# Expert loop of the attention plus mixture-of-experts kernel: fewer semaphore waits on the Scalar and Vector engines, and ten answer buffers instead of five

A Trainium2 kernel in raw Bass, reviewed for correctness before it was run.

## The reference

~~~python
import numpy as np
import jax
import jax.numpy as jnp
def _softmax(x, axis=-1):
    return jax.nn.softmax(x, axis=axis)
def _gelu(x):
    return jax.nn.gelu(x, approximate=True)
def _silu(x):
    return jax.nn.silu(x)
def _sigmoid(x):
    return jax.nn.sigmoid(x)
def _layernorm(x, axis=-1, eps=1e-05):
    m = jnp.mean(x, axis=axis, keepdims=True)
    v = jnp.var(x, axis=axis, keepdims=True)
    return (x - m) / jnp.sqrt(v + eps)
def _scatter_add(tgt, idx, src, axis=0):
    return tgt.at[idx].add(src)
def _segment_sum(src, seg, n):
    return jax.ops.segment_sum(src, seg, n)
kernel_name = 'mk_xattn_ffn_d1_seqx_r8_f5a9f1'
def setup_inputs(seed: int=0):
    np.random.seed(seed)
    _w = jnp.asarray
    def _rec_inputs():
        import jax
        import jax.numpy as jnp
        _rk = jax.random.key(seed)
        x = 0.0002417 + 0.9998 * jax.random.normal(jax.random.fold_in(_rk, 1), (16, 256, 128), jnp.float32)
        _lenS = 256 - jax.random.randint(jax.random.fold_in(_rk, 7), (16,), 0, max(1, 256 // 4) + 1, jnp.int32)
        _lenS2 = 64 - jax.random.randint(jax.random.fold_in(_rk, 8), (16,), 0, max(1, 64 // 4) + 1, jnp.int32)
        _ctx_1024P = jax.random.normal(jax.random.fold_in(_rk, 11), (16, 16, 128), jnp.float32)
        _ctx_1024c = jax.random.dirichlet(jax.random.fold_in(_rk, 511), 0.3 * jnp.ones((16,), jnp.float32), (16, 64))
        _ctx_1024t = jnp.einsum('bsk,bkd->bsd', _ctx_1024c, _ctx_1024P)
        _ctx_1024t = _ctx_1024t * jax.lax.rsqrt(jnp.mean(jnp.square(_ctx_1024t)) + 1e-12) * 0.953939
        ctx_1024 = 7.22013e-05 + 1.00017 * (_ctx_1024t + 0.3 * jax.random.normal(jax.random.fold_in(_rk, 611), (16, 64, 128), jnp.float32))
        return (x, ctx_1024)
    x, ctx_1024 = _rec_inputs()
    def _L0_xattn_setup():
        import jax, jax.numpy as jnp
        import numpy as np
        D_MODEL = 128
        B, S = (4, 256)
        key = jax.random.key(seed)
        ks = jax.random.split(key, 10)
        s = 1.0 / np.sqrt(D_MODEL)
        return {'k': jax.random.normal(ks[0], (B, S, D_MODEL), jnp.float32), 'v': jax.random.normal(ks[1], (B, S, D_MODEL), jnp.float32), 'q': jax.random.normal(ks[2], (B, S, D_MODEL), jnp.float32), 'Wk': jax.random.normal(ks[3], (D_MODEL, D_MODEL), jnp.float32) * s, 'Wv': jax.random.normal(ks[4], (D_MODEL, D_MODEL), jnp.float32) * s, 'bv': jnp.zeros((D_MODEL,), jnp.float32), 'Wq': jax.random.normal(ks[5], (D_MODEL, D_MODEL), jnp.float32) * s, 'bq': jnp.zeros((D_MODEL,), jnp.float32), 'Wo': jax.random.normal(ks[6], (D_MODEL, D_MODEL), jnp.float32) * s, 'bo': jnp.zeros((D_MODEL,), jnp.float32)}
    _L0_xattn_all = _L0_xattn_setup()
    _L0_xattn_in = {k: v for k, v in _L0_xattn_all.items() if k in ('Wk', 'Wv', 'bv', 'Wq', 'bq', 'Wo', 'bo')}
    del _L0_xattn_all
    def _L0_ffn_setup():
        import jax, jax.numpy as jnp
        import numpy as np
        E = 8
        K = 2
        D = 128
        F = 512
        EPS = 1e-05
        def _layernorm(h, g, b):
            mu = h.mean(axis=-1, keepdims=True)
            var = ((h - mu) ** 2).mean(axis=-1, keepdims=True)
            return (h - mu) * jax.lax.rsqrt(var + EPS) * g[:, None, :] + b[:, None, :]
        key = jax.random.key(seed)
        ks = jax.random.split(key, 8)
        B, S = (2, 256)
        x = jax.random.normal(ks[0], (B, S, D), dtype=jnp.float32)
        Wr = jax.random.normal(ks[1], (D, E), dtype=jnp.float32) / np.sqrt(D)
        br = jnp.zeros((E,), dtype=jnp.float32)
        W1 = jax.random.normal(ks[2], (E, D, F), dtype=jnp.float32) / np.sqrt(D)
        b1 = jnp.zeros((E, F), dtype=jnp.float32)
        g1 = jnp.ones((E, F), dtype=jnp.float32)
        be1 = jnp.zeros((E, F), dtype=jnp.float32)
        W2 = jax.random.normal(ks[3], (E, F, D), dtype=jnp.float32) / np.sqrt(F)
        b2 = jnp.zeros((E, D), dtype=jnp.float32)
        g2 = jnp.ones((E, D), dtype=jnp.float32)
        be2 = jnp.zeros((E, D), dtype=jnp.float32)
        return {'x': x, 'Wr': Wr, 'br': br, 'W1': W1, 'b1': b1, 'g1': g1, 'be1': be1, 'W2': W2, 'b2': b2, 'g2': g2, 'be2': be2}
    _L0_ffn_all = _L0_ffn_setup()
    _L0_ffn_in = {k: v for k, v in _L0_ffn_all.items() if k in ('Wr', 'br', 'W1', 'b1', 'g1', 'be1', 'W2', 'b2', 'g2', 'be2')}
    del _L0_ffn_all
    return {'x': x, 'ctx_1024': ctx_1024, 'L0_xattn_Wk': _L0_xattn_in['Wk'], 'L0_xattn_Wv': _L0_xattn_in['Wv'], 'L0_xattn_bv': _L0_xattn_in['bv'], 'L0_xattn_Wq': _L0_xattn_in['Wq'], 'L0_xattn_bq': _L0_xattn_in['bq'], 'L0_xattn_Wo': _L0_xattn_in['Wo'], 'L0_xattn_bo': _L0_xattn_in['bo'], 'L0_ffn_Wr': _L0_ffn_in['Wr'], 'L0_ffn_br': _L0_ffn_in['br'], 'L0_ffn_W1': _L0_ffn_in['W1'], 'L0_ffn_b1': _L0_ffn_in['b1'], 'L0_ffn_g1': _L0_ffn_in['g1'], 'L0_ffn_be1': _L0_ffn_in['be1'], 'L0_ffn_W2': _L0_ffn_in['W2'], 'L0_ffn_b2': _L0_ffn_in['b2'], 'L0_ffn_g2': _L0_ffn_in['g2'], 'L0_ffn_be2': _L0_ffn_in['be2']}
def reference(x, ctx_1024, L0_xattn_Wk, L0_xattn_Wv, L0_xattn_bv, L0_xattn_Wq, L0_xattn_bq, L0_xattn_Wo, L0_xattn_bo, L0_ffn_Wr, L0_ffn_br, L0_ffn_W1, L0_ffn_b1, L0_ffn_g1, L0_ffn_be1, L0_ffn_W2, L0_ffn_b2, L0_ffn_g2, L0_ffn_be2):
    import jax
    import jax.numpy as jnp
    def _L0_xattn_ref(k, v, q, Wk, Wv, bv, Wq, bq, Wo, bo):
        import jax, jax.numpy as jnp
        import numpy as np
        D_MODEL = 128
        B, S = (4, 256)
        kp = jnp.einsum('bsd,ed->bse', k, Wk)
        vp = jnp.einsum('bsd,ed->bse', v, Wv) + bv
        qp = jnp.einsum('bsd,ed->bse', q, Wq) + bq
        scale = 1.0 / jnp.sqrt(jnp.float32(kp.shape[-1]))
        scores = jnp.einsum('bqd,bkd->bqk', qp, kp) * scale
        probs = jax.nn.softmax(scores, axis=-1)
        ctx = jnp.einsum('bqk,bkd->bqd', probs, vp)
        return jnp.einsum('bqd,ed->bqe', ctx, Wo) + bo
    def _L0_ffn_ref(x, Wr, br, W1, b1, g1, be1, W2, b2, g2, be2):
        import jax, jax.numpy as jnp
        import numpy as np
        E = 8
        K = 2
        D = 128
        F = 512
        EPS = 1e-05
        def _layernorm(h, g, b):
            mu = h.mean(axis=-1, keepdims=True)
            var = ((h - mu) ** 2).mean(axis=-1, keepdims=True)
            return (h - mu) * jax.lax.rsqrt(var + EPS) * g[:, None, :] + b[:, None, :]
        B, S, _ = x.shape
        xt = x.reshape(-1, D)
        logits = xt @ Wr + br
        p = jax.nn.softmax(logits, axis=-1)
        probs, idx = jax.lax.top_k(p, K)
        probs = probs / probs.sum(axis=-1, keepdims=True)
        h = jnp.einsum('td,edf->etf', xt, W1) + b1[:, None, :]
        h = _layernorm(jax.nn.relu(h), g1, be1)
        y = jnp.einsum('etf,efd->etd', h, W2) + b2[:, None, :]
        y = _layernorm(jax.nn.relu(y), g2, be2)
        gate = (jax.nn.one_hot(idx, E, dtype=x.dtype) * probs[..., None]).sum(axis=1)
        out = jnp.einsum('te,etd->td', gate, y)
        return out.reshape(B, S, D)
    x = x + _L0_xattn_ref(ctx_1024, ctx_1024, _layernorm(x, axis=-1), L0_xattn_Wk, L0_xattn_Wv, L0_xattn_bv, L0_xattn_Wq, L0_xattn_bq, L0_xattn_Wo, L0_xattn_bo)
    x = x + _L0_ffn_ref(_layernorm(x, axis=-1), L0_ffn_Wr, L0_ffn_br, L0_ffn_W1, L0_ffn_b1, L0_ffn_g1, L0_ffn_be1, L0_ffn_W2, L0_ffn_b2, L0_ffn_g2, L0_ffn_be2)
    return x
_drawn_inputs = setup_inputs
def setup_inputs(seed=0):
    import zlib
    import numpy as np
    out = dict(_drawn_inputs(seed))
    spreads = {'L0_xattn_bv': (0.0, 0.1),
     'L0_xattn_bq': (0.0, 0.1),
     'L0_xattn_bo': (0.0, 0.1),
     'L0_ffn_br': (0.0, 0.1),
     'L0_ffn_b1': (0.0, 0.1),
     'L0_ffn_g1': (1.0, 0.2),
     'L0_ffn_be1': (0.0, 0.1),
     'L0_ffn_b2': (0.0, 0.1),
     'L0_ffn_g2': (1.0, 0.2),
     'L0_ffn_be2': (0.0, 0.1)}
    factors = {}
    for name, (base, spread) in spreads.items():
        noise = np.random.default_rng([zlib.crc32(name.encode()), seed]).standard_normal(out[name].shape)
        drawn = base * np.exp(spread * noise) if base else spread * noise
        out[name] = jnp.asarray(drawn.astype(out[name].dtype))
    for name, factor in factors.items():
        out[name] = (out[name] * factor).astype(out[name].dtype)
    return out
~~~

## The kernel before

This version passed the check below.

Parts that the change does not touch are left out, as marked.

~~~python
import concourse.bass as bass
import numpy as np
from concourse import mybir
from contextlib import ExitStack
F32, F16, BF16, U32, I32 = (mybir.dt.float32, mybir.dt.float16, mybir.dt.bfloat16, mybir.dt.uint32,
                            mybir.dt.int32)
ALU = mybir.AluOpType
ACT = mybir.ActivationFunctionType
AX = mybir.AxisListType
class Count:
    def __init__(self, sem):
        self.sem, self.n = sem, 0
    def up(self, ins):
        ins.then_inc(self.sem, 1)
        self.n += 1
def build(nc, A, out):
    P = 128
    B, S, D = A["x"].shape
    KEYS = A["ctx_1024"].shape[1]
    TOKENS = B * S
    TILES = TOKENS // P
    E, _, F = A["L0_ffn_W1"].shape
    K = 2
    FC = F // P
    GT = 4
    GROUPS = TILES // GT
    EPS = 1e-5
    SCALE = float(D) ** -0.5
    CTX_TILES = B * KEYS // P
    REGION = TOKENS + P
    SLOT_TILES = K * TOKENS // P + E - 1
    SPARE = E - 1
    TRASH = (E + SPARE) * P
    PACK = 8
    PACKS = -(-SLOT_TILES // PACK)
    AHEAD = GROUPS // 2
    WHOLE = -(-(AHEAD * GT * K * P - E * (P - 1)) // P) // PACK * PACK
    W_PACKS = WHOLE // PACK
    LEVELS = GROUPS - AHEAD + 2
    RUNS = LEVELS * E
    D_PACKS = max(W_PACKS, PACKS - W_PACKS)
    BITS = (E - 1).bit_length()
    ROW = 2 * D + 4
    MANTISSA, BIAS, LN2 = 23, 127, 0.6931471805599453
    SC_TOP = (74, 77)
    FIRST = 2 * GT
    assert GT * P == 2 * S and 2 * KEYS == P
    ctx = ExitStack()
    with ctx:
        def sb(name, shape, dt=F32):
            return ctx.enter_context(nc.sbuf_tensor(name, shape, dt))
        def signal(name):
            return ctx.enter_context(nc.semaphore(name))
        bank = [ctx.enter_context(nc.psum_tensor(f"bank{i}", [P, 512], F32)) for i in range(8)]
        slots = nc.dram_tensor("slot_rows", (E * REGION + SPARE * P, ROW), F16).ap()
        slot_words = slots.bitcast(U32)
        w2_sums = nc.dram_tensor("w2_sums", (2, E * D), F32).ap()
        answers = nc.dram_tensor("answers", (TRASH + K * TOKENS, D), F32).ap()
# ... lines 59 to 84 left out
        x2 = sb("x2", [P, TILES, D + E])
        cx = sb("cx", [P, CTX_TILES, D])
        cxT = sb("cxT", [P, CTX_TILES * P])
        w4 = sb("w4", [P, 4, D])
# ... lines 89 to 114 left out
        NB = E * F // P
# ... lines 116 to 146 left out
        prob = sb("prob", [P, GT, KEYS])
        psum_ = sb("psum_", [P, GT])
        rsum = sb("rsum", [P, GT])
        pT = sb("pT", [P, 2, P])
        xt = sb("xt", [P, GT, D])
        lg0 = sb("lg0", [P, GT, E])
        lg = sb("lg", [P, GT, E])
        top = sb("top", [P, TILES, 8])
        topi = sb("topi", [P, GT, 8], U32)
        oh = sb("oh", [P, GROUPS, K, GT, E])
        mask = [sb(f"mask{n}", [P, GT * E], BF16) for n in range(2)]
        pick = sb("pick", [P, K, GT * E])
        pos = sb("pos", [P, 2, K, GT], U32)
        pay = [sb(f"pay{n}", [P, K, GT, ROW], F16) for n in range(2)]
        gd = sb("gd", [P, TILES])
        ge_ = sb("ge_", [P, TILES])
        gs = sb("gs", [P, TILES])
        gate = sb("gate", [P, K, TILES])
        shares = sb("shares", [P, K, GROUPS, GT, E])
        partsT = zero_rows[:, :, :].rearrange("p n r -> p (n r)")[0:2 * GT * E, 0:GROUPS * P].bitcast(F32)
        cnti = sb("cnti", [P, (LEVELS - 1) * E], I32)
        nti = sb("nti", [P, (LEVELS - 1) * E], I32)
        level = sb("level", [P, (LEVELS + 1) * E])
        of_two = sb("of_two", [P, (LEVELS + 1) * E - 1])
        of_four = sb("of_four", [P, (LEVELS + 1) * E - 3])
        whole = level[:, E:2 * E]
        ntri = sb("ntri", [P, E, E])
        ends_at = sb("ends_at", [P, RUNS])
        steps = sb("steps", [P, 2, RUNS])
        ended = sb("ended", [P, RUNS])
        added = sb("added", [P, 2, RUNS])
        place = sb("place", [P, 2, 2])
        row_tab = sb("row_tab", [1, SLOT_TILES], U32)
        packed = sb("packed", [1, PACKS], U32)
        tail = sb("tail", [1, E], U32)
        NX = 11
        NZ = 5
        CH = P + 2
        xsT = [kb_room[:, n * P:(n + 1) * P].bitcast(F16).rearrange("p (h t) -> p h t", h=2) for n in range(NX)]
        NW, NS, LEAD = 12, 8, 2
        words_of = sb("words_of", [P, NW, 2], U32)
        rh = [sb(f"rh{n}", [P, 2 + FC * CH], F16) for n in range(3)]
        vo_all = vo[:, :, :].rearrange("p c d -> p (c d)")
        squares = vo_all[:, 0:2 * P + 1]
        s2, vv = ([sb(f"{name}_{n}", [P, 1]) for n in range(4)] for name in ("s2", "vv"))
        sd, rs = ([sb(f"{name}_{n}", [P, 2]) for n in range(4)] for name in ("sd", "rs"))
        u, ur = ([cxT[:, n * D:(n + 1) * D] for n in range(at, at + 3)] for at in (0, 3))
        rg = [sb(f"rg_{n}", [P, 1]) for n in range(4)]
        st2 = [sb(f"st2_{n}", [P, 6]) for n in range(4)]
        mv2 = [sb(f"mv2_{n}", [P, 2]) for n in range(4)]
        w_ = [cx[:, n, :] for n in range(3)]
        z = [vo_all[:, n * D:(n + 1) * D] for n in range(3, 3 + NZ)]
        w2_flat = w2f[:, :, :].rearrange("p c d -> p (c d)")
        HG = GROUPS // 2
        ya = [t[:, n * GT * D:(n + 1) * GT * D].rearrange("p (i d) -> p i d", i=GT)
              for t in (w1f, w2_flat) for n in range(GROUPS)]
        ya = [ya[K * g:K * g + K] for g in range(GROUPS)]
        H = E // 2
        WK, WQ, WV, WO = (w4[:, q, :] for q in range(4))
        psX, psH, psY = bank[0:2], bank[2:5], bank[5:8]
        N_TAB = PACKS * PACK
        REGION_TILES = REGION // P
        def flat(name):
            return A[name].rearrange("e f -> (e f)")
        def row1(name):
            return A[name].rearrange("(o n) -> o n", o=1)
        def repeat(row, n):
            return row.rearrange("p (a d) -> p a d", a=1).to_broadcast([1, n, row.shape[1]])
        def cols(t, e_):
            return t[:, e_ * F:(e_ + 1) * F]
        def unit(t, n):
            return t[n % FC][:, n // FC * H * P:(n // FC + 1) * H * P].rearrange("p (e f) -> p e f", e=H)
        def unit_in(t, n):
            return t.rearrange("p (e c f) -> p e c f", e=E, c=FC)[:, n // FC * H:(n // FC + 1) * H, n % FC, :]
        def of_chunk(t, c):
            return t.rearrange("p (e c f) -> p e c f", e=E, c=FC)[:, :, c, :]
        LAG1, LAG2 = 2, 4
        def sd1(j):
            return sd[(j + LAG1) % 4][:, 0:1]
        def rs1(j):
            return rs[(j + LAG1) % 4][:, 0:1]
        def sd2(j):
            return sd[(j + LAG2) % 4][:, 1:2]
        def rs2(j):
            return rs[(j + LAG2) % 4][:, 1:2]
        def rooted(p):
            return p - LAG1 + 1
        def rh_own(j, c):
            return rh[j % 3][:, 2 + c * CH:2 + c * CH + P]
        def rh_then_one(j, c):
            return rh[j % 3][:, 2 + c * CH:2 + c * CH + P + 1]
# ... lines 238 to 241 left out
        SHARE_AT = 16
# ... lines 243 to 276 left out
        PE_SETUP = ("wr_mean", "wkq", "ctxT0", "key_col", "wo", "keys0", "key_bias0", "ctxT1", "sdT0", "wvo",
                    "values0", "key_bias1", "keys1", "gains", "sdT1", "values1", "values2")
        ACT_SETUP = ("ctxT0", "key_col", "wo", "keys0", "key_bias0", "sdT0", "ctxT1", "wvo", "vb", "values0",
# ... lines 280 to 304 left out
        s_gm, s_ss, s_ss3, p_tot, s_tot, s_scale, s_w1x = (signal(n) for n in (
            "gains", "square_sums", "gain_square", "pe_totals", "totals", "scale", "w1_less_last"))
        p_rows, s_rows_, st_sums, ld_off, s_c2, p_low, s_low = (signal(n) for n in (
            "pe_w2_rows", "w2_rows", "w2_sums", "ld_offset", "c2", "pe_low", "low_copied"))
# ... lines 309 to 312 left out
        s_place, p_place, s_tab = (signal(n) for n in ("places", "pe_places", "tables"))
        p_h, s_rh, s_rl, p_y, s_hsum, s_s2, s_vv, s_std1, s_u, s_ur, s_st2, s_ag2, s_std2, s_w, \
            s_rs, s_z = (signal(n) for n in (
                "pe_h", "r_hi", "r_lo", "pe_y", "sum", "square_diag", "var1", "std1",
                "affine", "relu2", "stats2", "aggr2", "std2", "gained", "rstd", "z"))
        s_row = [signal(f"rows{n}") for n in range(NX)]
        s_ans = [signal(f"answer{n}") for n in range(NZ)]
        s_rg = signal("gate_over_sd")
        s_word = [signal(f"words{n}") for n in range(NS)]
        s_backs = [signal(f"back{n}") for n in range(3)]
        s_back_last = signal("back_last_second")
        s_back = [s_backs[max(g - GROUPS + 3, 0)] for g in range(GROUPS)]
        q_res, s_res, s_out = (signal(n) for n in ("chain_result", "result", "stored"))
        def scattered(n):
            return 16 * K * GT * (n // 2 + 1)
        def answered(j):
            return 16 * (j // NZ + 1)
        LESS_LAST = {2: {2: (0,), 16: (1,), 17: (2,), 21: (3,)}, 3: {3: (4,), 5: (5,), 7: (6,), 9: (7,)}}
        CENTRE = {5: {10: (0,), 11: (1,), 12: (2,), 13: (3,), 14: (4,), 15: (5,), 17: (6,), 18: (7,), 19: (8,), 20: (9,),
# ... lines 332 to 335 left out
        UP_LO = {7: {14: (3,)}, 8: {4: (4,), 6: (5,), 8: (6,), 10: (7,)}}
        DOWN_SQUARES = {2: (0, 1), 3: (2, 3)}
        UP_SQUARES = {3: (0,), 4: (1, 2, 3)}
        UP_HI = {5: (0, 1, 2), 6: (3, 4, 5, 6)}
        DOWN_HI = {7: (1, 2, 3)}
        UP_BY_PE, DOWN_BY_PE = 3, 4
        FIRST_BY_PE = (2, 3, 4)
# ... lines 343 to 350 left out
        def sync(eng):
            for h in range(2):
                tiles = slice(h * CTX_TILES // 2, (h + 1) * CTX_TILES // 2)
                eng.dma_start(cx[:, tiles, :], ctx_in[:, tiles, :]).then_inc(ld_ctx[h], 16)
            eng.dma_start(bcol[:, 0:1], A["L0_xattn_bq"].rearrange("(p o) -> p o", o=1)).then_inc(ld_bq, 16)
            def tokens(g):
# ... lines 357 to 421 left out
            def answers_back(g):
                done = min(group_done(g), SLOT_TILES)
                for j in range(done - NZ, done):
                    eng.wait_ge(s_ans[j % NZ], answered(j))
                for k in range(K):
                    eng.dma_start(ya[g][k].rearrange("p (b q) d -> p b (q d)", q=2), ans_v[k, g]).then_inc(
# ... lines 428 to 453 left out
        def gpsimd(eng):
# ... lines 455 to 498 left out
                                  base=0, pattern=[[-1, P]], channel_multiplier=1)
            eng.wait_ge(s_zeros, 1)
            eng.iota(zero_rows[:, :, 2 * D:].bitcast(U32)[:, :, 0], [[P, E + SPARE]], base=0, channel_multiplier=1)
            eng.affine_select(out=below[:, :], in_=onesb[:, :], compare_op=ALU.is_gt, fill=0.0, base=0,
                              pattern=[[1, P]], channel_multiplier=-1)
            eng.affine_select(out=not_below[:, :], in_=onesb[:, :], compare_op=ALU.is_ge, fill=0.0, base=0,
                              pattern=[[-1, P]], channel_multiplier=1)
            eng.affine_select(out=digits[:, :, :], in_=digits[:, :, :], compare_op=ALU.is_equal, fill=0.0, base=0,
                              pattern=[[-PACK, D_PACKS], [-1, PACK]], channel_multiplier=1)
            eng.affine_select(out=tri[:, :, :], in_=ones[:, 0:E * E].rearrange("p (a b) -> p a b", a=E),
                              compare_op=ALU.is_ge, fill=0.0, base=0, pattern=[[1, E], [-1, E]],
                              channel_multiplier=0).then_inc(s_const, 1)
            for n in range(2):
                c, first = (FIRST, 0) if n == 0 else (TILES - FIRST, FIRST)
                from_act(eng, f"key_bias{n}")
                for b in range(c // 2):
                    of_tile = kb[0:c, first // 2 + b:first // 2 + b + 1, :].to_broadcast([c, 2, KEYS])
                    t = eng.affine_select(out=kb_tile[n][:, 2 * b:2 * b + 2, :], in_=of_tile, compare_op=ALU.is_equal,
                                          fill=0.0, base=-2 * b, pattern=[[-1, 2], [0, KEYS]], channel_multiplier=1)
                t.then_inc(s_sel, 1)
            def payload_out(g, k, i):
                if i == 0 and k == 0:
                    eng.wait_ge(s_pos, g + 1)
                    eng.wait_ge(s_lo, g + 1)
                    eng.wait_ge(s_gated, g + 1)
                if i == 0 and k == 1:
                    eng.wait_ge(s_copy[g % 2], 16 * (g // 2 + 1))
                eng.indirect_dma_start(
                    slot_words, bass.IndirectOffsetOnAxis(ap=pos[:, g % 2, k, i:i + 1], axis=0),
                    pay[g % 2][:, k, i, :].bitcast(U32), None).then_inc(s_sc[g % 2], 16)
            for g in range(GROUPS):
                for k in range(K):
                    for i in range(GT):
                        if g < GROUPS - 1 or k == 0:
                            payload_out(g, k, i)
            def answer(j):
                eng.wait_ge(s_z, j + 1)
                eng.indirect_dma_start(
                    answers, bass.IndirectOffsetOnAxis(ap=words_of[:, j % NW, 0:1], axis=0),
                    z[j % NZ], None).then_inc(s_ans[j % NZ], 16)
            regs = [eng.alloc_register(f"word_row{n}") for n in range(2 * E)]
            rows = []
            def words(j):
                if j == 0:
                    eng.wait_ge(s_tab, 1)
                    for n in range(2):
                        eng.wait_ge(s_sc[n], scattered(AHEAD - 2 + n))
                if j == WHOLE:
                    eng.wait_ge(s_tab, 2)
                    eng.wait_ge(s_zero, 16 * (E + 1))
                    for n in range(2):
                        eng.wait_ge(s_sc[n], scattered(GROUPS - 2 + n))
                if j % E == 0:
                    half_regs = regs[j // E % 2 * E:(j // E % 2 + 1) * E]
                    table = row_tab[0:1, 0:WHOLE] if j < WHOLE else row_tab[0:1, :]
                    n = min(E, table.shape[1] - j)
                    eng.load(half_regs[0:n], table[:, j:j + n])
                    rows[:] = [eng.snap(r, min_val=0, max_val=E * REGION + (SPARE - 1) * P) for r in half_regs[0:n]]
                if j >= NW:
                    eng.wait_ge(s_ans[(j - NW) % NZ], answered(j - NW))
                eng.dma_start(words_of[:, j % NW, :], slot_words[bass.ds(rows[j % E], P), D:]).then_inc(s_word[j % NS], 16)
            for j in range(LEAD):
                words(j)
            for p in range(SLOT_TILES + 4):
                if 0 <= p - 4 < SLOT_TILES:
                    answer(p - 4)
                if p + LEAD < SLOT_TILES:
                    words(p + LEAD)
                if p % 3 == 2 and p // 3 < GT:
                    payload_out(GROUPS - 1, 1, p // 3)
        @block.tensor
        def tensor(eng):
            def mm(dst, lhsT, rhs, start=True, stop=True):
                return eng.matmul(dst, lhsT, rhs, start=start, stop=stop)
            def mm_beside(dst, lhsT, rhs, start=False):
                return eng.matmul(dst, lhsT, rhs, start=start, stop=False, skip_group_check=True)
            ones_b = ones[:, :].bitcast(BF16)[:, 0:P]
            def keep(n):
                for _ in range(n):
                    mm(bank[2][:, 3 * P:], ones_b, ones_b)
            done = []
            def ctxT(h):
                eng.wait_ge(ld_ctx[h], 16)
                for c in range(4):
                    t = eng.transpose(bank[2 + h][:, c * P:(c + 1) * P], cx[:, h * 4 + c, :], ident[:, :])
                ends(p_setup, PE_SETUP, f"ctxT{h}", done, t)
            def keys(h):
# ... lines 586 to 858 left out
            def down_lo(j):
                ps = psY[j % 3]
                eng.wait_ge(s_rl, j + 1)
                for c in range(FC):
                    wh = chunk(w2h, j, c)
                    mm_beside(ps[:, 0:D], rl[j % 2][:, c, :], wh)
                    t = mm_beside(ps[:, D + P:D + 2 * P + 1], rl[j % 2][:, c, :], one_then_rh(j, c))
                t.then_inc(p_y, 1)
            def chunk(t, j, c):
                return t[c][:, bass.ds(off[j], P)]
# ... lines 869 to 922 left out
        def scalar(eng):
            def copy(dst, src):
                return eng.activation(dst, src, ACT.Copy)
            done = []
            def setup(step, dst, src, scale=1.0):
                from_pe(eng, step)
                ends(c_setup, ACT_SETUP, step, done, eng.activation(dst, src, ACT.Copy, scale=scale))
            def ctxT(h):
                setup(f"ctxT{h}", cxT[:, h * 512:(h + 1) * 512], bank[2 + h][:, :])
# ... lines 932 to 943 left out
            def root_guess(v, y_, sem):
                eng.activation(y_, v.bitcast(U32), ACT.Exp, bias=guess0[:, 0:1], scale=-0.5 * LN2 / (1 << MANTISSA)
                               ).then_inc(sem, 1)
            def root1_guess(n):
# ... lines 948 to 958 left out
            def probs(g):
# ... lines 960 to 962 left out
                for i in range(GT):
                    n, to = g * GT + i, by_place(i)
                    t = eng.activation(ex[:, to, :], bank[1][:, i * KEYS:(i + 1) * KEYS], ACT.Exp, bias=nmax[:, i:i + 1],
                                       scale=rstd1[:, n:n + 1], accum_out=psum_[:, to:to + 1])
                t.then_inc(s_prob, 1)
            def pT_copy(g):
# ... lines 969 to 978 left out
            def xt_(g):
# ... lines 980 to 983 left out
                for i in range(GT):
                    t = eng.activation(xt[:, i, :], x2[:, g * GT + i, 0:D], ACT.Identity, bias=nmr2[:, i:i + 1],
                                       scale=rstd2[:, i:i + 1])
                t.then_inc(s_xt, 1)
            def pay_hi(g):
# ... lines 989 to 1002 left out
            def w_down(n):
                eng.wait_ge(s_w2c, (n // FC + 1) * H)
                eng.activation(unit(w2h, n), unit_in(w2_flat, n), ACT.Copy, scale=sc[:, 1:2]).then_inc(s_w2h, 1)
            def w_up(n):
                eng.activation(unit(w1h, n), unit_in(w1f[:, :], n), ACT.Copy, scale=sc[:, 0:1]).then_inc(s_w1h, 1)
            def w_rows_copy(h):
                eng.wait_ge(p_rows, h + 1)
                copy(half(w2_rows, h), bank[6 + h][0:2, :]).then_inc(s_rows_, 1)
            def c2_scaled():
                eng.wait_ge(ld_off, 32)
                eng.activation(c2[:, :], c2[:, :], ACT.Copy, scale=sc[:, 1:2]).then_inc(s_c2, 1)
            def scaled_ident():
                eng.wait_ge(s_const, 1)
                for n in range(2):
                    eng.activation(ident_sc[n], ident[:, :], ACT.Copy, scale=sc[:, n:n + 1])
                eng.activation(minus16, ident16[:, :], ACT.Copy, scale=-1.0)
            def low_copy(k, dst):
                eng.wait_ge(p_low, k + 1)
# ... lines 1021 to 1076 left out
                xt_(n - 1)
                if n == 2:
                    pT_copy(2)
                pay_hi(n - 1)
                gate_exp(n - 1)
                if n == 1:
                    pT_copy(1)
                if n < GROUPS:
                    x2_copy(n)
                if n == 1:
                    sd_rows(1)
                if n == 4:
                    w_rows_copy(0)
                if n == 2:
                    eng.wait_ge(ld_w2[0], 16)
                    eng.wait_ge(ld_w2[1], 16)
                for c in DOWN_SQUARES.get(n, ()):
                    square_sum(1, w2_flat, w1h, c)
                if n == min(UP_SQUARES):
                    eng.wait_ge(ld_b1, 16)
                    eng.wait_ge(s_w1x, E)
                for c in UP_SQUARES.get(n, ()):
                    square_sum(0, w1f[:, :], w1l, c)
                if n == min(UP_HI):
                    eng.wait_ge(s_scale, 1)
                    scaled_ident()
                if n == 7:
                    w_up_low(0)
                    c2_scaled()
                for e_ in UP_HI.get(n, ()):
                    w_up(e_)
                for e_ in DOWN_HI.get(n, ()):
                    w_down(e_)
            def share_copy():
                eng.wait_ge(p_share, 1)
                eng.wait_ge(s_zero, 16 * (E + 1))
                copy(partsT, psX[0][0:2 * GT * E, :]).then_inc(s_shareT, 1)
            def relu1(j):
                eng.wait_ge(p_h, j + 1)
                if j >= 3:
                    eng.wait_ge(p_y, j - 2)
                eng.activation(rh_all(j), psH[j % 3][:, :].rearrange("p (c n) -> p c n", c=FC), ACT.Relu
                               ).then_inc(s_rh, 1)
            def sum_(j):
                eng.wait_ge(p_y, j + 1)
                if j >= 2:
                    eng.wait_ge(s_s2, j - 1)
                eng.activation(square_mask[j % 2][:, P:P + 1], psY[j % 3][:, D + P:D + P + 1], ACT.Copy, scale=-1.0 / F
                               ).then_inc(s_hsum, 1)
            def std1(j):
                eng.wait_ge(s_s2, j + 1)
                eng.activation(vv[j % 4][:, :], s2[j % 4][:, :], ACT.Relu).then_inc(s_vv, 1)
                eng.wait_ge(s_vv, j + 1)
                if j >= 4:
                    eng.wait_ge(s_rs, rooted(j - 2))
                eng.activation(sd1(j), vv[j % 4][:, :], ACT.Sqrt, bias=epsS[:, 0:1], scale=1.0 / F
                               ).then_inc(s_std1, 1)
            def relu2(j):
                eng.wait_ge(s_u, j + 1)
                if j >= 3:
                    eng.wait_ge(s_w, j - 2)
                eng.activation(ur[j % 3], u[j % 3], ACT.Relu).then_inc(s_ur, 1)
            def std2(j):
                eng.wait_ge(s_ag2, j + 1)
                if j >= 2:
                    eng.wait_ge(s_rs, rooted(j))
                eng.activation(sd2(j), mv2[j % 4][:, 1:2], ACT.Sqrt, bias=epsS[:, 1:2]).then_inc(s_std2, 1)
            def gate_share(j):
                eng.wait_ge(s_rs, rooted(j + LAG2))
                eng.wait_ge(s_word[j % NS], 16 * (j // NS + 1))
                eng.activation(rg[j % 4][:, :], rs2(j), ACT.Copy, scale=words_of[:, j % NW, 1:2].bitcast(F32)
                               ).then_inc(s_rg, 1)
            def scaled(j):
                eng.wait_ge(s_rg, j + 1)
                if j >= NZ:
                    eng.wait_ge(s_ans[j % NZ], answered(j - NZ))
                eng.activation(z[j % NZ], w_[j % 3], ACT.Copy, scale=rg[j % 4][:, :]).then_inc(s_z, 1)
            w_down_low(0)
            w_down(4)
            w_down_low(1)
            w_down(5)
            w_down(6)
            w_down(7)
            w_down_low(2)
            w_down_low(3)
            relu1(0)
            relu1(1)
            eng.activation(y1[:, 0:1], ones[:, 0:1], ACT.Sqrt)
            for p in range(SLOT_TILES + LAG2):
                if 0 < p and p + 1 < SLOT_TILES:
                    relu1(p + 1)
                if 0 <= p - 1 < SLOT_TILES:
                    sum_(p - 1)
                if 0 <= p - 3 < SLOT_TILES:
                    std2(p - 3)
                if 0 <= p - 4 < SLOT_TILES:
                    gate_share(p - 4)
                if 0 <= p - 2 < SLOT_TILES:
                    relu2(p - 2)
                if 0 <= p - 4 < SLOT_TILES:
                    scaled(p - 4)
                if 0 <= p - 1 < SLOT_TILES:
                    std1(p - 1)
                if p == SHARE_AT + 1:
                    share_copy()
            for g in range(GROUPS - 1):
                eng.wait_ge(s_res, g + 1)
                eng.dma_start(out_v[:, 2 * g:2 * g + 2, :, :], pairs(ya[g][1])).then_inc(s_out, 16)
        @block.vector
        def vector(eng):
            stat, root1, root2, smx, sums, tops, poss, scl, tabs, gat = (Count(q) for q in (
                q_stat, q_root1, q_root2, q_max, q_sum, q_top, q_pos, q_scale, q_tab, q_gate))
            def wkq_centred():
                wkq_ = Count(q_wkq)
                from_pe(eng, "wr_mean")
                eng.scalar_tensor_tensor(out=ident_wr[:, D:], in0=bank[6][:, 256:256 + E], scalar=-1.0 / D, in1=wr[:, :],
# ... lines 1193 to 1226 left out
            def root1_(n):
# ... lines 1228 to 1236 left out
                eng.tensor_tensor(dev1[:, tiles], v, r, ALU.mult).then_inc(s_sd, 1)
                root1.up(eng.tensor_scalar(nrstd1[:, tiles], r, -1.0, None, ALU.mult))
            def max_(g):
                maxima(g)
# ... lines 1241 to 1251 left out
            def normed(g):
# ... lines 1253 to 1257 left out
                eng.tensor_tensor(prob[:, :, :], ex[:, :, :], per_key(rsum[:, :]), ALU.mult).then_inc(s_norm, 1)
            def stats2(g, scores=None):
                if scores is not None:
                    maxima(scores)
                eng.wait_ge(s_x2, g + 1)
                for i in range(GT):
                    t = eng.bn_stats(st[:, i, :], x2[:, g * GT + i, 0:D])
                    if i == 0 and scores is not None:
                        max_scaled(scores)
                stat.up(t)
# ... lines 1268 to 1274 left out
                if g >= 1:
                    eng.wait_ge(s_guess2, g)
                eng.tensor_scalar(ve2[:, :], mv[:, :, 1], EPS, None, ALU.add).then_inc(s_var, 1)
            def root2_(k, g):
                if k == 0:
# ... lines 1280 to 1339 left out
            def gains():
                from_pe(eng, "gains")
                scl.up(eng.tensor_copy(gbT[:, :], bank[6][:, 0:2 * NB]))
                eng.tensor_scalar(gm[:, :, 0], bank[6][:, 0:NB], 1.0 / F, None, ALU.mult)
                eng.tensor_copy(gm[:, :, 1], bank[6][:, NB:2 * NB]).then_inc(s_gm, 1)
                eng.wait_ge(q_scale, scl.n)
# ... lines 1346 to 1348 left out
            def weight_scale(k):
# ... lines 1350 to 1362 left out
                if k == 3:
                    scl.up(eng.tensor_scalar(half_exp[:, :], bound[:, :].bitcast(U32), MANTISSA + 1, None,
                                             ALU.logical_shift_right))
                if k == 4:
                    scl.up(eng.tensor_tensor(sc_exp[:, :], top_exp[:, :], half_exp[:, :], ALU.subtract))
                if k == 5:
                    scl.up(eng.tensor_scalar(sc[:, :].bitcast(U32), sc_exp[:, :], MANTISSA, None, ALU.logical_shift_left))
                if k == 6:
                    eng.scalar_tensor_tensor(out=epsS[:, :], in0=sc[:, :], scalar=EPS, in1=sc[:, :], op0=ALU.mult,
# ... lines 1372 to 1400 left out
            def whole_places(k):
                eng.wait_ge(q_tab, tabs.n)
                if k == 0:
                    tabs.up(eng.tensor_scalar(nti[:, 0:E], cnti[:, 0:E], P.bit_length() - 1, None,
                                              ALU.arith_shift_right))
                if k == 1:
# ... lines 1407 to 1412 left out
                if k == 4:
                    tabs.up(eng.tensor_scalar(ended[:, 0:E], ends_at[:, 0:E], slot_col[:, 0:1], None, ALU.is_le))
                if k == 5:
                    tabs.up(eng.tensor_tensor(added[:, :, 0:E], steps[:, :, 0:E], as_row(ended[:, 0:E], 2), ALU.mult))
# ... lines 1417 to 1426 left out
            def counts():
                eng.wait_ge(p_base, GROUPS)
                tabs.up(eng.tensor_scalar(cnti[:, :], rows_by, float(P - 1), None, ALU.add))
            def tails():
                eng.wait_ge(p_base, GROUPS + 1)
                eng.tensor_copy(tail[:, :], base[0:1, 0:E]).then_inc(s_tail, 1)
            def rest_places(k):
                eng.wait_ge(q_tab, tabs.n)
                n = (LEVELS + 1) * E
                if k == 0:
                    tabs.up(eng.tensor_scalar(nti[:, :], cnti[:, :], P.bit_length() - 1, None, ALU.arith_shift_right))
                if k == 1:
                    tabs.up(eng.tensor_copy(level[:, 2 * E:], nti[:, :]))
# ... lines 1440 to 1447 left out
                if k == 5:
                    eng.tensor_scalar(steps[:, 0, RUNS - 1:], level[:, n - 1:], -1.0, float(REGION_TILES), ALU.mult, ALU.add)
                    tabs.up(eng.tensor_scalar(ended[:, :], ends_at[:, :], slot_col[:, 1:2], None, ALU.is_le))
                if k == 6:
                    tabs.up(eng.tensor_tensor(added[:, :, :], steps[:, :, :], as_row(ended[:, :], 2), ALU.mult))
# ... lines 1453 to 1458 left out
            def gate_rows(g, k):
                tiles = slice(g * GT, (g + 1) * GT)
                to = [pay[g % 2][:, k, :, 2 * D + 2:2 * D + 4].bitcast(F32)[:, :, 0] for k in range(K)]
                if k == 0:
                    eng.wait_ge(s_gexp, g + 1)
                    gat.up(eng.tensor_scalar(gs[:, tiles], ge_[:, tiles], 1.0, None, ALU.add))
                    return
                eng.wait_ge(q_gate, gat.n)
# ... lines 1467 to 1509 left out
            for n in range(1, GROUPS + 1):
                stats2(n - 1, n if 2 < n < GROUPS else None)
                weights(n, 2)
                if 2 < n < GROUPS:
# ... lines 1514 to 1547 left out
                    words(0)
                pay_lo(n - 1)
                weights(n, 16)
                if last:
                    rest_places(0)
                gate_rows(n - 1, 0)
                weights(n, 17)
                if last:
                    rest_places(1)
                picked(n - 1)
                gate_rows(n - 1, 1)
                weights(n, 18)
                if last:
                    rest_places(2)
                pos_(n - 1)
                weights(n, 19)
                if last:
                    rest_places(3)
                gate_rows(n - 1, 2)
                weights(n, 20)
                weights(n, 21)
                if n == 1:
                    gains()
            gates()
            rest_places(4)
            rest_places(5)
            rest_places(6)
            rest_places(7)
            w_down_lo(4)
            words(1)
            w_down_lo(5)
            tails()
            w_down_lo(6)
            w_down_lo(7)
            eng.wait_ge(ld_g2, 16)
            eng.wait_ge(s_c2, 1)
            off = {}
            def r_lo(j):
                eng.wait_ge(s_rh, j + 1)
                if j >= 2:
                    eng.wait_ge(p_y, j - 1)
                eng.scalar_tensor_tensor(out=rl[j % 2][:, :, :], in0=psH[j % 3][:, :].rearrange("p (c n) -> p c n", c=FC),
                                         scalar=0.0, in1=rh_all(j), op0=ALU.max, op1=ALU.subtract).then_inc(s_rl, 1)
            def square_sums(j):
                eng.wait_ge(s_hsum, j + 1)
                if j >= 4:
                    eng.wait_ge(s_vv, j - 3)
                eng.tensor_tensor_reduce(squares[:, :], psY[j % 3][:, D:D + 2 * P + 1], square_mask[j % 2][:, :], 1.0, 0.0,
                                         ALU.mult, ALU.add, s2[j % 4][:, :]).then_inc(s_s2, 1)
            def columns(j):
                off[j] = column(eng, regs[j // PACK], j)
                for t in (c2, g2):
                    eng.lower_ap(t[:, bass.ds(off[j], D)])
            def affine(j):
                eng.wait_ge(s_rs, rooted(j + LAG1))
                if j >= 3:
                    eng.wait_ge(s_ur, j - 2)
                eng.scalar_tensor_tensor(out=u[j % 3], in0=psY[j % 3][:, 0:D], scalar=rs1(j),
                                         in1=c2[:, bass.ds(off[j], D)], op0=ALU.mult, op1=ALU.add).then_inc(s_u, 1)
            def bstats2(j):
                eng.wait_ge(s_ur, j + 1)
                eng.bn_stats(st2[j % 4][:, :], ur[j % 3]).then_inc(s_st2, 1)
            def aggr2(j):
                eng.wait_ge(s_st2, j + 1)
                if j >= 4:
                    eng.wait_ge(s_std2, j - 3)
                eng.bn_aggr(mv2[j % 4][:, :], st2[j % 4][:, :]).then_inc(s_ag2, 1)
            def gained(j):
                eng.wait_ge(s_ag2, j + 1)
                if j >= 3:
                    eng.wait_ge(s_z, j - 2)
                eng.scalar_tensor_tensor(out=w_[j % 3], in0=ur[j % 3], scalar=mv2[j % 4][:, 0:1],
                                         in1=g2[:, bass.ds(off[j], D)], op0=ALU.subtract, op1=ALU.mult).then_inc(s_w, 1)
            def roots(p):
                if p - LAG1 < SLOT_TILES:
                    eng.wait_ge(s_std1, p - LAG1 + 1)
                if p >= LAG2:
                    eng.wait_ge(s_std2, p - LAG2 + 1)
                if p >= LAG2 + 4:
                    eng.wait_ge(s_z, p - LAG2 - 3)
                eng.reciprocal(rs[p % 4][:, :], sd[p % 4][:, :]).then_inc(s_rs, 1)
            for p in range(SLOT_TILES + LAG2):
                if p < SLOT_TILES:
                    r_lo(p)
                if p == 0:
                    eng.wait_ge(s_tab, 2)
                    regs = pack_regs(eng, 0, PACKS)
                    shares_()
                if p == 1:
                    shares_added()
                if 0 <= p - 2 < SLOT_TILES:
                    columns(p - 2)
                if p >= LAG1:
                    roots(p)
                if 0 <= p - 3 < SLOT_TILES:
                    aggr2(p - 3)
                if 0 <= p - 2 < SLOT_TILES:
                    affine(p - 2)
                if 0 <= p - 1 < SLOT_TILES:
                    square_sums(p - 1)
                if 0 <= p - 3 < SLOT_TILES:
                    gained(p - 3)
                if 0 <= p - 2 < SLOT_TILES:
                    bstats2(p - 2)
            res = Count(q_res)
            at = {}
            def loaded(g, k):
                eng.wait_ge(s_back[g], 16 * (K * (GROUPS - 2) if g < GROUPS - 2 else k + 1))
            def with_first(g):
                eng.wait_ge(p_off, g + 1)
                loaded(g, 0 if g == GROUPS - 1 else 1)
                with_sums = offset_bank(g)[:, :].rearrange("p (i d) -> p i d", i=GT)
                if g < 2:
                    eng.wait_ge(q_res, at[g])
                    with_sums = group(x2, g)[:, :, 0:D]
                res.up(eng.tensor_tensor(ya[g][0], with_sums, ya[g][0], ALU.add))
                at[g] = res.n
            def with_second(g, tiles):
                if g in FIRST_BY_PE:
# ... lines 1667 to 1693 left out
_INS = ["x", "ctx_1024", "L0_xattn_Wk", "L0_xattn_Wv", "L0_xattn_bv", "L0_xattn_Wq", "L0_xattn_bq",
        "L0_xattn_Wo", "L0_xattn_bo", "L0_ffn_Wr", "L0_ffn_br", "L0_ffn_W1", "L0_ffn_b1", "L0_ffn_g1",
        "L0_ffn_be1", "L0_ffn_W2", "L0_ffn_b2", "L0_ffn_g2", "L0_ffn_be2"]
def kernel(**inputs):
# ... lines 1698 to 1701 left out
    for name in _INS:
        a = np.ascontiguousarray(inputs[name])
        arrays[f"in_{name}"] = a
        args[name] = nc.dram_tensor(f"in_{name}", a.shape, mybir.dt.from_np(a.dtype),
                                    kind="ExternalInput").ap()
    out = nc.dram_tensor("out_0", inputs["x"].shape, mybir.dt.float32, kind="ExternalOutput").ap()
# ... lines 1708 to 1711 left out
~~~

## The change

The change takes out of the expert loop's Scalar and Vector streams the waits that an earlier wait on the same engine, or a chain through another engine, already implies. The scaled answers get `NW = 2 * NZ` buffers, the five new ones in dead tiles of `cx`. Reuse of an answer buffer is then ordered by the word load of the same slot, which already waits for the scatter ten tiles back, so `scaled` no longer waits on a DMA. Waits whose cover runs out at the end of the loop stay, restricted to the last trips.

~~~diff
--- before.py
+++ after.py
@@ -182,9 +182,9 @@
         NX = 11
         NZ = 5
         CH = P + 2
         xsT = [kb_room[:, n * P:(n + 1) * P].bitcast(F16).rearrange("p (h t) -> p h t", h=2) for n in range(NX)]
-        NW, NS, LEAD = 12, 8, 2
+        NW, NS, LEAD = 2 * NZ, 8, 2
         words_of = sb("words_of", [P, NW, 2], U32)
         rh = [sb(f"rh{n}", [P, 2 + FC * CH], F16) for n in range(3)]
         vo_all = vo[:, :, :].rearrange("p c d -> p (c d)")
         squares = vo_all[:, 0:2 * P + 1]
@@ -194,9 +194,9 @@
         rg = [sb(f"rg_{n}", [P, 1]) for n in range(4)]
         st2 = [sb(f"st2_{n}", [P, 6]) for n in range(4)]
         mv2 = [sb(f"mv2_{n}", [P, 2]) for n in range(4)]
         w_ = [cx[:, n, :] for n in range(3)]
-        z = [vo_all[:, n * D:(n + 1) * D] for n in range(3, 3 + NZ)]
+        z = [vo_all[:, n * D:(n + 1) * D] for n in range(3, 3 + NZ)] + [cx[:, n, :] for n in range(3, 3 + NW - NZ)]
         w2_flat = w2f[:, :, :].rearrange("p c d -> p (c d)")
         HG = GROUPS // 2
         ya = [t[:, n * GT * D:(n + 1) * GT * D].rearrange("p (i d) -> p i d", i=GT)
               for t in (w1f, w2_flat) for n in range(GROUPS)]
@@ -534,9 +534,9 @@
             def answer(j):
                 eng.wait_ge(s_z, j + 1)
                 eng.indirect_dma_start(
                     answers, bass.IndirectOffsetOnAxis(ap=words_of[:, j % NW, 0:1], axis=0),
-                    z[j % NZ], None).then_inc(s_ans[j % NZ], 16)
+                    z[j % NW], None).then_inc(s_ans[j % NZ], 16)
             regs = [eng.alloc_register(f"word_row{n}") for n in range(2 * E)]
             rows = []
             def words(j):
                 if j == 0:
@@ -1112,46 +1112,34 @@
                 eng.wait_ge(s_zero, 16 * (E + 1))
                 copy(partsT, psX[0][0:2 * GT * E, :]).then_inc(s_shareT, 1)
             def relu1(j):
                 eng.wait_ge(p_h, j + 1)
-                if j >= 3:
-                    eng.wait_ge(p_y, j - 2)
                 eng.activation(rh_all(j), psH[j % 3][:, :].rearrange("p (c n) -> p c n", c=FC), ACT.Relu
                                ).then_inc(s_rh, 1)
             def sum_(j):
                 eng.wait_ge(p_y, j + 1)
-                if j >= 2:
-                    eng.wait_ge(s_s2, j - 1)
                 eng.activation(square_mask[j % 2][:, P:P + 1], psY[j % 3][:, D + P:D + P + 1], ACT.Copy, scale=-1.0 / F
                                ).then_inc(s_hsum, 1)
             def std1(j):
                 eng.wait_ge(s_s2, j + 1)
                 eng.activation(vv[j % 4][:, :], s2[j % 4][:, :], ACT.Relu).then_inc(s_vv, 1)
                 eng.wait_ge(s_vv, j + 1)
-                if j >= 4:
-                    eng.wait_ge(s_rs, rooted(j - 2))
                 eng.activation(sd1(j), vv[j % 4][:, :], ACT.Sqrt, bias=epsS[:, 0:1], scale=1.0 / F
                                ).then_inc(s_std1, 1)
             def relu2(j):
                 eng.wait_ge(s_u, j + 1)
-                if j >= 3:
-                    eng.wait_ge(s_w, j - 2)
                 eng.activation(ur[j % 3], u[j % 3], ACT.Relu).then_inc(s_ur, 1)
             def std2(j):
                 eng.wait_ge(s_ag2, j + 1)
-                if j >= 2:
-                    eng.wait_ge(s_rs, rooted(j))
                 eng.activation(sd2(j), mv2[j % 4][:, 1:2], ACT.Sqrt, bias=epsS[:, 1:2]).then_inc(s_std2, 1)
             def gate_share(j):
                 eng.wait_ge(s_rs, rooted(j + LAG2))
                 eng.wait_ge(s_word[j % NS], 16 * (j // NS + 1))
                 eng.activation(rg[j % 4][:, :], rs2(j), ACT.Copy, scale=words_of[:, j % NW, 1:2].bitcast(F32)
                                ).then_inc(s_rg, 1)
             def scaled(j):
                 eng.wait_ge(s_rg, j + 1)
-                if j >= NZ:
-                    eng.wait_ge(s_ans[j % NZ], answered(j - NZ))
-                eng.activation(z[j % NZ], w_[j % 3], ACT.Copy, scale=rg[j % 4][:, :]).then_inc(s_z, 1)
+                eng.activation(z[j % NW], w_[j % 3], ACT.Copy, scale=rg[j % 4][:, :]).then_inc(s_z, 1)
             w_down_low(0)
             w_down(4)
             w_down_low(1)
             w_down(5)
@@ -1583,49 +1571,39 @@
             eng.wait_ge(s_c2, 1)
             off = {}
             def r_lo(j):
                 eng.wait_ge(s_rh, j + 1)
-                if j >= 2:
-                    eng.wait_ge(p_y, j - 1)
                 eng.scalar_tensor_tensor(out=rl[j % 2][:, :, :], in0=psH[j % 3][:, :].rearrange("p (c n) -> p c n", c=FC),
                                          scalar=0.0, in1=rh_all(j), op0=ALU.max, op1=ALU.subtract).then_inc(s_rl, 1)
             def square_sums(j):
                 eng.wait_ge(s_hsum, j + 1)
-                if j >= 4:
-                    eng.wait_ge(s_vv, j - 3)
                 eng.tensor_tensor_reduce(squares[:, :], psY[j % 3][:, D:D + 2 * P + 1], square_mask[j % 2][:, :], 1.0, 0.0,
                                          ALU.mult, ALU.add, s2[j % 4][:, :]).then_inc(s_s2, 1)
             def columns(j):
                 off[j] = column(eng, regs[j // PACK], j)
                 for t in (c2, g2):
                     eng.lower_ap(t[:, bass.ds(off[j], D)])
             def affine(j):
                 eng.wait_ge(s_rs, rooted(j + LAG1))
-                if j >= 3:
-                    eng.wait_ge(s_ur, j - 2)
                 eng.scalar_tensor_tensor(out=u[j % 3], in0=psY[j % 3][:, 0:D], scalar=rs1(j),
                                          in1=c2[:, bass.ds(off[j], D)], op0=ALU.mult, op1=ALU.add).then_inc(s_u, 1)
             def bstats2(j):
                 eng.wait_ge(s_ur, j + 1)
                 eng.bn_stats(st2[j % 4][:, :], ur[j % 3]).then_inc(s_st2, 1)
             def aggr2(j):
                 eng.wait_ge(s_st2, j + 1)
-                if j >= 4:
-                    eng.wait_ge(s_std2, j - 3)
                 eng.bn_aggr(mv2[j % 4][:, :], st2[j % 4][:, :]).then_inc(s_ag2, 1)
             def gained(j):
                 eng.wait_ge(s_ag2, j + 1)
-                if j >= 3:
+                if j + LAG2 - 1 >= SLOT_TILES:
                     eng.wait_ge(s_z, j - 2)
                 eng.scalar_tensor_tensor(out=w_[j % 3], in0=ur[j % 3], scalar=mv2[j % 4][:, 0:1],
                                          in1=g2[:, bass.ds(off[j], D)], op0=ALU.subtract, op1=ALU.mult).then_inc(s_w, 1)
             def roots(p):
                 if p - LAG1 < SLOT_TILES:
                     eng.wait_ge(s_std1, p - LAG1 + 1)
-                if p >= LAG2:
+                else:
                     eng.wait_ge(s_std2, p - LAG2 + 1)
-                if p >= LAG2 + 4:
-                    eng.wait_ge(s_z, p - LAG2 - 3)
                 eng.reciprocal(rs[p % 4][:, :], sd[p % 4][:, :]).then_inc(s_rs, 1)
             for p in range(SLOT_TILES + LAG2):
                 if p < SLOT_TILES:
                     r_lo(p)
~~~

## The check

The check is the build for the chip, then a run in the instruction-level simulator with its race detector on. The run must end, and the outputs must be finite and agree with the reference within bounds. The ways it can end:

A. it passes
B. a data race: two accesses to the same memory (SBUF, PSUM or DRAM) that nothing orders, a PSUM bank conflict among them
C. a semaphore race: a wait that different increments can meet, or an increment or clear that is not ordered with a wait and can change what the wait sees
D. deadlock or hang: instructions wait on each other for ever, whether the build finds the cycle, the simulator stops, or the run times out
E. NaN or inf turns up in an output or on the way
F. wrong values: finite, but they differ from the reference by more than the check allows
G. a read of memory that was never written or still holds another tile's data, or an access out of bounds
H. the build refuses the kernel: no space, an operand or instruction that the hardware rules do not allow, or a check of the builder such as low-precision accumulation
I. the chip stops the program with an error

## The review, before the run

Sizes: `SLOT_TILES` = 64 + 7 = 71, `NZ` = 5, `NW` = 10, `NS` = 8, `LEAD` = 2. Trip numbers below are p of each engine's own loop.

**Removed Scalar waits**
- `relu1(j)` runs at trip j-1. `sum_(j-3)` at trip j-2 already waited for `p_y >= j-2`, so `rh[j%3]` is free.
- `sum_(j)`: `std1(j-2)` at trip j-1 waited for `s_s2 >= j-1`. `square_mask` is safe.
- `std1(j)`: `gate_share(j-3)` in the same trip waits for `s_rs >= j`, more than the old j-3.
- `std2(j)`: its `s_ag2 >= j+1` comes from Vector trip j+3, after `roots(j)`.
- `relu2(j)`: `s_u >= j+1` comes from `affine(j)` at Vector trip j+2. `gained(j-3)` ran at trip j.

**Removed Vector waits**
- `r_lo(j)`: `square_sums(j-2)` at trip j-1 waited for `s_hsum`, which follows `p_y >= j-1`. `rl[j%2]` is free.
- `square_sums(j)`: `s_hsum >= j+1` is Scalar trip j+1. `std1(j-4)` was trip j-3.
- `affine(j)`: `bstats2(j-3)` waited for `s_ur >= j-2`.
- `aggr2(j)`: `bstats2(j)` waited for `relu2(j)`, after `std2(j-4)`.
- `gained(j)`: `roots(j+3)` waits for `std1(j+1)` at Scalar trip j+2. `scaled(j-3)` was trip j+1. The last three trips keep an `s_z` wait.
- `roots(p)`: `std1(p-2)` and `std2(p-4)` share Scalar trip p-1, with `std2` first, so `s_std1` covers both columns of `sd`. It also covers `gate_share(p-8)` reading `rs`. Trips 73 and 74 take the `s_std2` branch with 70 and 71.

**Answer buffers.** `cx` has 8 tiles. `w_` holds 0 to 2 and the new `z` holds 3 to 7, so bounds and shapes agree. The old contents were transposed in setup, and Scalar waited for that before copying `cxT`. For reuse, `words(j)` waits for answer j-10, its DMA raises `s_word`, `gate_share(j)` waits for that, and `scaled(j)` follows. The same wait protects `words_of`. No cycle appears: `words(j)` at Pool trip j-2 waits for an answer issued at trip j-6.

**Answer semaphores, the place that deserves least trust.** There are still only five: `.then_inc(s_ans[j % NZ], 16)`. Answers i and i+5 share one. Before, `eng.wait_ge(s_ans[j % NZ], answered(j - NZ))` in `scaled` kept answer i+5 from being issued until answer i had landed, for every tile.

Now only Pool's wait in `words` can do that. In the steady state it works. `words(j)` at trip j-2 waits for answer j-10, and answer j-5 is issued at trip j-1.

The cover needs `words(i+10)` to exist, so i <= 60. The last call is `words(70)`, which waits for answer 60. Nothing holds answers 66 to 70 until 61 to 65 have landed. Answer 66 waits only for `s_z >= 67`, whose chain through `words(66)` reaches answer 56.

The remaining reader is `answers_back(g)`, which waits for `s_ans[j % NZ]` over `range(done - NZ, done)`.
- For the last group `done` is 71 and each threshold is the semaphore's final total, so that wait is unambiguous.
- `group_done` is not shown. The worst tile count through group g is 8(g+1)+7, which gives about 63 for group 6.
- Its waits then include answers 61 and 62 at 16·13 = 208 on `s_ans[1]` and `s_ans[2]`. Answers 66 and 67 add to the same semaphores, unordered with 61 and 62.
- Any `done` from 62 to 70 has this fault.

The Trainium skill's page on DMA bandwidth and descriptors says that two DMAs in flight on one semaphore can fill each other's count, and that sharing a queue does not order completions. In simulated time five trips probably outlast one scatter, so values would likely be right. A detector that follows ordering rather than timing should still object. The order is closed only if `group_done(6)` reaches 71 or the simulator treats Pool's queue as completing in order.

**Other.** `s_word` is unchanged and sound: `words(j+8)` follows the `s_z` wait of answer j+2. Numerics do not change. New operands are plain SBUF slices.

Chances: A 0.25, B 0.08, C 0.60, D 0.02, E 0.01, F 0.02, G 0.01, H 0.01, I 0.00.
Forecast: C

## The result

The version failed with a semaphore race.

~~~text
SemaphoreRace: Pool (I-2116) increments semaphore 235:answer1 from 208 to 224 and is not ordered after SP (I-797)'s wait for it >= 208, which can be met by Pool (I-2064) (incremented it to 208) and also by this update: on hardware the wait may pass after either.
~~~

## The repair

A later version passed the same check. Against the failing version:

~~~diff
--- before.py
+++ after.py
@@ -527,18 +527,20 @@
                     slot_words, bass.IndirectOffsetOnAxis(ap=pos[:, g % 2, k, i:i + 1], axis=0),
                     pay[g % 2][:, k, i, :].bitcast(U32), None).then_inc(s_sc[g % 2], 16)
             for g in range(GROUPS):
                 for k in range(K):
                     for i in range(GT):
                         if g < GROUPS - 1 or k == 0:
                             payload_out(g, k, i)
             def answer(j):
                 eng.wait_ge(s_z, j + 1)
+                if j + NZ >= SLOT_TILES:
+                    eng.wait_ge(s_ans[j % NZ], answered(j - NZ))
                 eng.indirect_dma_start(
                     answers, bass.IndirectOffsetOnAxis(ap=words_of[:, j % NW, 0:1], axis=0),
                     z[j % NW], None).then_inc(s_ans[j % NZ], 16)
             regs = [eng.alloc_register(f"word_row{n}") for n in range(2 * E)]
             rows = []
             def words(j):
                 if j == 0:
                     eng.wait_ge(s_tab, 1)
                     for n in range(2):
~~~

## Why

**The lines at fault.** The change deletes these two lines from `scaled`:

`if j >= NZ:`
`eng.wait_ge(s_ans[j % NZ], answered(j - NZ))`

They looked like protection for the buffer `z[j % NZ]` alone, and with ten buffers that task moves elsewhere. They had a second effect. `answer(j)` waits for `s_z >= j + 1`, so no answer was issued before the answer five places earlier had landed.

The scatter still raises `s_ans[j % NZ]`. There are now ten buffers and still five semaphores, and answers i and i+5 share one.

**The arithmetic of the message.** `SLOT_TILES` is 71, and `answered(j)` is `16 * (j // NZ + 1)`.
- On `s_ans[1]` the increments come from answers 1, 6, 11 and so on.
- Answer 61 is the 13th and takes the count from 192 to 208. Answer 66 is the 14th and takes it from 208 to 224.
- By these values I-2064 is answer 61 and I-2116 is answer 66.
- SP waits for 208 on that semaphore in `answers_back`, over `range(done - NZ, done)`. For that range to contain 61, `done` lies between 62 and 66, so this is not a wait with `done` at 71.

**Why it shows only at the end.** `words(j)` waits for answer j-10. `words(i+10)` runs at Pool trip i+8, and answer i+5 is issued at trip i+9. Pool has therefore seen answer i land before it issues answer i+5, as long as `words(i+10)` exists.

The last call is `words(70)`, which covers i = 60. Pool issues answers 66 to 70 without having waited for answers 61 to 65. SP's wait for 208 can then be met by increments from answer 61 or from answer 66, which is what the tool says.

**The repair.** In `answer`:

`if j + NZ >= SLOT_TILES:`
`eng.wait_ge(s_ans[j % NZ], answered(j - NZ))`

The condition holds for j from 66 to 70, exactly the answers that `words` leaves uncovered. Answer 66 is now issued only after `s_ans[1]` has reached 208, so only increments up to answer 61 can meet SP's wait. The same holds for the other four semaphores. This restores an order between two DMAs and is a cure. It adds no cycle: each awaited scatter was issued five Pool trips earlier.

**What has nothing to do with it.** The repair puts back none of the other removed waits in the Scalar and Vector streams, and it keeps the ten `z` buffers and `NW = 2 * NZ`. It passes, so the check has no objection to those.

**Not settled.** `group_done` is among the lines left out, so the evidence does not say which group's read-back held the wait, nor the exact `done`. The tool reports one pair. Whether further pairs among answers 62 to 70 would also have been reported is not shown.

## On a chip

It could do harm: the Trainium skill's page "DMA: Bandwidth & Descriptors" states that two DMAs in flight on one semaphore can fill each other's count, because each engine adds its own share when it finishes. By the code, SP could then start loading `ya` from `answers` while rows of answer 61 had not landed, and old DRAM contents could then be added into the output. How often answers 61 and 66 would really be in flight together, five trips apart, is not shown (not run).

## The review in hindsight

The review was right, and named the semaphore, the value 208 and the pair of answers 61 and 66.

The deciding step was to stop treating the deleted wait as a buffer guard only: "kept answer i+5 from being issued until answer i had landed, for every tile". It then asked up to which i the substitute in `words` exists. "The cover needs `words(i+10)` to exist, so i <= 60" gives the five uncovered answers, the same set that the repair's condition selects.

It also followed the semaphore to its remaining reader, `answers_back`, and separated the last group, whose thresholds are final totals, from earlier ones.

Its choice of group 6 rests on an estimate, since `group_done` is left out. The message fits it, because 208 on `answer1` needs `done` from 62 to 66, but does not confirm it. The reservation that the simulator might treat Pool's queue as completing in order is answered by the result: it does not.

## What to carry to other kernels

Before deleting a wait because its buffer is now guarded elsewhere, list every semaphore whose increments that wait kept in order, and every other engine that waits on them. When the number of buffers grows and the number of semaphores does not, two DMAs can be in flight on one semaphore, and an intermediate threshold no longer tells which has landed. Where a later trip's wait takes over an ordering, count the last trips: the cover ends where that later trip does not exist.
